# A change to a kernel

A Trainium2 kernel in Tile for eight cores. Each change is traced through the code before it is run; then its result is given, and at the end why.

## The inputs

From the reference program:

~~~python
kernel_name = 'mk_prb_d2_jaxref_r8_865e07'
~~~

The reference program's inputs, by name, type and shape, before any split over the cores:

~~~text
L0_attn_x: bfloat16 [4, 1024, 128]
L0_attn_Wq: bfloat16 [128, 128]
L0_attn_Wk: bfloat16 [128, 128]
L0_attn_Wv: bfloat16 [128, 128]
L0_attn_Wo: bfloat16 [128, 128]
L0_attn_q_scale: bfloat16 [16]
L0_attn_k_scale: bfloat16 [16]
L0_ffn_router_w: bfloat16 [128, 8]
L0_ffn_router_b: bfloat16 [8]
L0_ffn_w1: bfloat16 [8, 128, 512]
L0_ffn_b1: bfloat16 [8, 512]
L0_ffn_w2: bfloat16 [8, 512, 128]
L0_ffn_b2: bfloat16 [8, 128]
L1_attn_ln_g: bfloat16 [128]
L1_attn_ln_b: bfloat16 [128]
L1_attn_W_in: bfloat16 [128, 640]
L1_attn_b_in: bfloat16 [640]
L1_attn_W_out: bfloat16 [256, 128]
L1_attn_b_out: bfloat16 [128]
L1_attn_gamma_q: bfloat16 [128]
L1_attn_beta_q: bfloat16 [128]
L1_attn_gamma_k: bfloat16 [128]
L1_attn_beta_k: bfloat16 [128]
L1_ffn_phi: bfloat16 [128, 64, 32]
L1_ffn_W: bfloat16 [64, 128, 128]
L1_ffn_b: bfloat16 [64, 128]
~~~

## The kernel

This version passes the check below. Parts that the changes do not touch are left out, as marked.

~~~python
from contextlib import ExitStack
import numpy as np
import ml_dtypes
import concourse.bass as bass
import concourse.tile as tile
from concourse import mybir
BF = mybir.dt.bfloat16
F32 = mybir.dt.float32
I32 = mybir.dt.int32
U32 = mybir.dt.uint32
OP = mybir.AluOpType
AF = mybir.ActivationFunctionType
AX = mybir.AxisListType
ET = mybir.EngineType
G8 = [list(range(8))]
# ... lines 16 to 87 left out
def kernel(tc, ins, outs):
# ... lines 89 to 91 left out
    par = pid % 2
    bat = pid // 2
# ... lines 94 to 98 left out
    with ExitStack() as ctx:
        W = ctx.enter_context(tc.sbuf_pool(name="W", bufs=1))
        sm = ctx.enter_context(tc.sbuf_pool(name="sm", bufs=1))
        eps5 = W.tile([128, 1], F32, name="eps5")
# ... lines 103 to 112 left out
        ident = cA[:, 0:128]
# ... lines 114 to 146 left out
        ones1 = W.tile([128, 128], BF, name="ones1")
# ... lines 148 to 153 left out
        bout = W.tile([128, 128], BF, name="bout")
        binv = W.tile([1, 256], BF, name="binv")
        phi = W.tile([128, 2048], BF, name="phi")
# ... lines 157 to 173 left out
        kT = W.tile([128, 1024], BF, name="kT")
# ... lines 175 to 181 left out
        gT = W.tile([8, 512], BF, name="gT")
# ... lines 183 to 195 left out
        def squares(src, i):
            sq = W.tile([128, 4, 128], BF, name=f"sq{i}")
            nc.vector.tensor_tensor(sq[:], src, src, OP.mult)
            nc.vector.tensor_reduce(ssq[:, 64 * i : 64 * i + 64], sq[:].rearrange("p a (h e) -> p (a h) e", e=8), AX.X, OP.add)
        def scaled(eng, src, dst, i):
            eng.tensor_tensor(
                dst.rearrange("p t (h e) -> p t h e", e=8),
                src.rearrange("p t (h e) -> p t h e", e=8),
                fac[:, 64 * i : 64 * i + 64].rearrange("p (t h) -> p t h", h=16).unsqueeze(3).broadcast_to([128, 4, 16, 8]),
                OP.mult,
            )
        def values(half):
            for s in range(4):
                c0 = 16 * (s % 2)
                nc.gpsimd.tensor_copy(
# ... lines 211 to 221 stand in the diff
            else:
                (nc.vector if eng == "v" else nc.gpsimd).tensor_scalar(qTm[:, h, :], qT[:], cF[:, h : h + 1], None, OP.mult)
        def router_a():
            for t in range(4):
                nc.vector.max(m8[:, t, :], lg[:, t, :])
# ... lines 227 to 229 left out
            nc.vector.tensor_tensor(lg[:], lg[:], m8[:, :, 0:1].broadcast_to([128, 4, 8]), OP.subtract)
            nc.scalar.activation(lg[:], lg[:], AF.Exp)
        def router_b():
            for j in range(2):
                nc.vector.tensor_tensor(
                    kp[:, j, :, :],
                    cF[:, 16:24].unsqueeze(1).broadcast_to([128, 4, 8]),
                    ixf[:, :, j : j + 1].broadcast_to([128, 4, 8]),
                    OP.is_equal,
                )
            nc.vector.tensor_tensor(kp[:, 0], kp[:, 0], kp[:, 1], OP.add)
            nc.vector.tensor_tensor(lg[:], lg[:], kp[:, 0], OP.mult)
            nc.vector.tensor_reduce(gs[:], lg[:], AX.X, OP.add)
        def router_c():
            nc.vector.reciprocal(gs[:], gs[:])
            nc.vector.tensor_tensor(gate[:], lg[:], gs[:].unsqueeze(2).broadcast_to([128, 4, 8]), OP.mult)
# ... lines 246 to 254 left out
        with tc.psum_pool(name="ps0", bufs=1) as ps0:
            nc.scalar.preload_act_table_set("natural_log_exp_and_others")
            wps = ps0.tile([128, 512], BF, name="wps")
            for j in range(4):
                nc.tensor.transpose(wps[:, j * 128 : j * 128 + 128], wraw[:, j, :], ident)
# ... lines 260 to 320 left out
            for i in range(3):
                nc.tensor.transpose(mps[:, i, :], m3b[:, i, :], ident)
            qps = ps0.tile([128, 512], BF, name="wps")
            for t in range(4):
                nc.tensor.transpose(qps[:, t * 128 : t * 128 + 128], q2[:, t, :], ident)
# ... lines 326 to 328 left out
            keys(ps0, "pps", 0)
            qmask(0)
            qmask(8)
            m16 = sm.tile([16, 3], F32, name="m16")
            nc.vector.tensor_reduce(m16[:], mps[:], AX.X, OP.max)
            nc.vector.tensor_tensor(m16[:, 1:2], m16[:, 1:2], m16[:, 2:3], OP.max)
            okh = sm.tile([16, 1], BF, name="okh")
            nc.vector.tensor_scalar(okh[:], m16[:, 1:2], m16[:, 0:1], ULIM, OP.mult, OP.is_le)
            okp = ps0.tile([128, 1], F32, name="qp")
            nc.tensor.matmul(okp[:], ones1[0:16, :], okh[:], start=True, stop=True)
            qmask(4, "a")
            qmask(12, "a")
            nc.vector.tensor_copy(mask[:].rearrange("p (a f) -> p a f", a=2), cA[:, 128:256].rearrange("p (a f) -> p a f", a=2)[:, bass.ds(par, 1), :].broadcast_to([128, 2, 64]))
            nc.vector.tensor_scalar(nshift[:], okp[:], 15.5, -1e30, OP.is_lt, OP.mult)
            nc.vector.tensor_scalar(nshift[:], nshift[:], -SHIFT, None, OP.add)
# ... lines 344 to 351 left out
        for s in range(4):
            pairs.append((1, [(s, 4, 0, 256), (s, 7, 256, 64), (s, 5, 320, 192)], [(0, 64), (256, 128)]))
        pairs.append((1, [(s, 6, 128 * s, 128) for s in range(4)], "quad"))
        for s in range(4):
# ... lines 356 to 362 stand in the diff
                psA = c2.enter_context(tc.psum_pool(name="psA", bufs=1))
                hp = c2.enter_context(tc.sbuf_pool(name="hp", bufs=3))
                pp = c2.enter_context(tc.sbuf_pool(name="pp", bufs=5))
                if safe:
# ... lines 367 to 370 left out
                    nc.vector.tensor_copy(amask[:].rearrange("p (a f) -> p a f", a=1), cS[:, 0:128].rearrange("p (a f) -> p a f", a=2)[:, bass.ds(par, 1), :])
                    tmask = sp_.tile([128, 256], BF, name="tmask")
                    nc.vector.tensor_copy(tmask[:].rearrange("p (a f) -> p a f", a=1), cS[:, 128:640].rearrange("p (a f) -> p a f", a=2)[:, bass.ds(par, 1), :])
                    mrow = sp_.tile([128, 4, 16], BF, name="mrow")
                    for t in range(4):
                        for h in range(16):
                            S = psS.tile([128, 2, 512], F32, name="S")
                            nk = 256 * (t + 1)
                            for b in range((nk + 511) // 512):
                                n = min(512, nk - 512 * b)
                                last = 512 * b + n == nk
                                nc.tensor.matmul(
                                    S[:, b, 0:n], qTm[:, h, 128 * t : 128 * t + 128], kT[:, 512 * b : 512 * b + n],
                                    start=True, stop=not last, skip_group_check=True,
                                )
                                if last:
                                    nc.tensor.matmul(S[:, b, n - 256 : n], ident, tmask[:], start=False, stop=True, skip_group_check=True)
                            mx = hp.tile([128, 1], F32, name="mx")
                            nc.vector.tensor_reduce(mx[:], S[:].rearrange("p b f -> p (b f)")[:, 0:nk], AX.X, OP.max)
                            nc.vector.tensor_scalar(mrow[:, t, h : h + 1], mx[:], -1.0, None, OP.mult)
                    nm = sp_.tile([16, 512], BF, name="nm")
                    mp = psA.tile([16, 512], BF, name="h")
                    for t in range(4):
                        nc.tensor.transpose(mp[:, 128 * t : 128 * t + 128], mrow[:, t, :], ident)
                    nc.vector.tensor_copy(nm[:], mp[:])
# ... lines 396 to 401 left out
                def scores(pr, jp):
                    half, segs, diag = pr
                    end = 256 * (half + 1)
                    S = psS.tile([128, 2, 512], F32, name="S")
                    P = pp.tile([128, 2, 512], BF, name="P")
# ... lines 407 to 427 left out
                def masks(diag, P, eng=None):
                    if diag == "quad":
                        for b in range(2):
                            v = P[:, b, :].rearrange("p (s f) -> p s f", s=4)[:, :, 0:64]
                            nc.vector.tensor_tensor(v, v, mask[:, 0:64].unsqueeze(1).broadcast_to([128, 4, 64]), OP.mult)
                    else:
                        for o, n in diag:
                            v = P[:, :, o : o + n]
                            (nc.gpsimd if eng and not o else nc.vector).tensor_tensor(v, v, mask[:, 0:n].unsqueeze(1).broadcast_to([128, 2, n]), OP.mult)
                def pv(pr, Ps):
# ... lines 438 to 440 left out
                    for s, kb, off, n in segs:
                        for j in range(4):
                            st = (half, j) not in started
                            started.add((half, j))
                            nc.tensor.matmul(
                                ND[half][32 * j : 32 * j + 32, s // 2, 256 - n : 256],
                                vz[:, kb, s, 32 * j : 32 * j + 32], Ps[j % 2][:, j // 2, off : off + n],
                                start=st, stop=False, tile_position=(0, 32 * j), skip_group_check=True,
# ... lines 449 to 451 left out
                def moe_h(m):
                    e, c = m // 4, m % 4
                    hps = psA.tile([128, 512], F32, name=hname())
                    nc.tensor.matmul(hps[:], w1[:, e, c * 128 : c * 128 + 128], xno[:], start=True, stop=True)
                    hs[m] = hp.tile([128, 512], BF, name="hsb")
                    nc.vector.tensor_scalar(hs[m][:], hps[:], prm[:, m : m + 1], 0.0, OP.add, OP.max)
                def moe_y(m):
                    e, c = m // 4, m % 4
                    if c == 0:
                        ypt[0] = psA.tile([128, 4, 128], F32, name="y")
                    y = ypt[0]
                    for t in range(4):
                        nc.tensor.matmul(y[:, t, :], hs[m][:, 128 * t : 128 * t + 128], w2[:, e, c, :], start=(c == 0 and t == 0), stop=(c == 3), skip_group_check=True)
                    if c == 3:
                        ge = gate[:, :, e : e + 1].broadcast_to([128, 4, 128])
                        if e == 7:
                            for t in range(4):
                                nc.vector.scalar_tensor_tensor(xm[:, t, :], y[:, t, :], gate[:, t, 7:8], xm[:, t, :], OP.mult, OP.add)
                        else:
                            tmp = hp.tile([128, 4, 128], F32, name="ytmp")
                            nc.vector.tensor_tensor(tmp[:], y[:], ge, OP.mult)
                            if e == 0:
                                nc.gpsimd.tensor_tensor(
                                    xm[:].rearrange("r t (o d) -> r t o d", o=1),
                                    tmp[:].rearrange("r t (o d) -> r t o d", o=1),
                                    x_sb[:, :, bass.ds(par, 1), :],
                                    OP.add,
                                )
                            else:
                                nc.gpsimd.tensor_tensor(xm[:], xm[:], tmp[:], OP.add)
                mq = [0]
                def moe_unit():
                    m = mq[0]
# ... lines 485 to 493 stand in the diff
                    nd[half] = sm.tile([128, 2, 256], BF, name=f"nd{half}")
                    nc.scalar.copy(nd[half][:], ND[half][:])
                def norm_b(half):
                    if not half:
                        both = psA.tile([128, 2, 256], F32, name="h")
                        dn[half] = [both[:, 0, :], both[:, 1, :]]
                    else:
                        dn[half] = [psA.tile([128, 256], F32, name=n)[:] for n in ("y", "h")]
                    for i in (1, 0):
                        for x in range(2):
                            nc.tensor.matmul(
                                dn[half][i], cB[:, (2 * i + x) * 128 : (2 * i + x) * 128 + 128], nd[half][:, x, :],
                                start=(x == 0 and (i == 1 or half == 1)), stop=True, skip_group_check=True,
                            )
                    dc[half] = sm.tile([128, 256], F32, name=f"dc{half}")
                    nc.vector.tensor_scalar(dc[half][:], dn[half][1], DLO, DHI, OP.max, OP.min)
                    rl[half] = sm.tile([128, 256], F32, name=f"rl{half}")
                    nc.scalar.activation(rl[half][:], dc[half][:], AF.Ln, scale=LNS)
                    nc.scalar.activation(rl[half][:], rl[half][:], AF.Exp, scale=-1.0)
                def norm_c(half):
                    nc.vector.scalar_tensor_tensor(attnT[:, 256 * half : 256 * half + 256], dn[half][0], LNS, rl[half][:], OP.mult, OP.mult)
                def norm_d(half):
                    g1 = sm.tile([128, 256], BF, name=f"g1{half}")
                    nc.vector.tensor_scalar(g1[:], dc[half][:], DLO * 2, None, OP.is_gt)
                    nc.vector.scalar_tensor_tensor(g1[:], dc[half][:], DHI / 2, g1[:], OP.is_lt, OP.mult)
                    nc.vector.tensor_reduce(gsm[:, half : half + 1], g1[:], AX.X, OP.min)
                if not safe:
                    moe_unit()
                prev = None
                last = None
                for i, pr in enumerate(pairs):
                    Ps = []
                    for jp in range(2):
                        slot = 2 * i + jp
                        hn[1] = slot
                        Ps.append(scores(pr, jp))
                        if slot == 13:
                            norm_b(0)
                        elif slot == 14:
                            norm_c(0)
                        elif slot == 15:
                            pass
                        else:
# ... lines 537 to 543 stand in the diff
                                    qmask(h, e)
                            if slot == 0:
                                router_a()
                            if slot == 1:
                                router_b()
                            if slot == 2:
                                router_c()
                            if slot == 5:
                                keys(psA, hname(), 1)
                            if slot == 7:
# ... lines 554 to 564 stand in the diff
                                nc.gpsimd.tensor_copy(phio[:], phi[:, bass.ds(pid * 256, 256)])
                    if prev is not None:
                        pv(*prev)
                    prev = (pr, Ps)
                    if i == 5:
                        norm_a(0)
                    if i == 7 and not safe:
                        norm_d(0)
                while mq[0] <= 32 and not safe:
                    moe_unit()
                wo = {}
                def out_mm(half):
                    wo[half] = psA.tile([128, 2, 256], F32, name=f"ND{half}")
                    for u in range(2):
                        t = 2 * half + u
                        nc.tensor.matmul(wo[half][:, u, 0:128], gT[:, 128 * t : 128 * t + 128], b2[:], start=(u == 0), stop=False, skip_group_check=True)
                    for u in range(2):
                        t = 2 * half + u
                        nc.tensor.matmul(wo[half][:, u, 0:128], attnT[:, 128 * t : 128 * t + 128], wT[:, 384:512], start=False, stop=True, skip_group_check=True)
                mv = {}
                def out_add(half):
                    hs = slice(2 * half, 2 * half + 2)
                    nc.vector.tensor_tensor(x1[:, hs, :], xm[:, hs, :], wo[half][:, :, 0:128], OP.add)
                    st = sm.tile([128, 2, 6], F32, name=f"l1{half}_s")
                    for u in range(2):
                        nc.vector.bn_stats(st[:, u, :], x1[:, 2 * half + u, :])
                    mv[half] = st
# ... lines 592 to 611 stand in the diff
                pv(*prev)
                norm_a(1)
# ... lines 614 to 654 stand in the diff
                    return XA[t // 2][:, R, 256 + 128 * (t % 2) : 384 + 128 * (t % 2)]
                EB = TW.tile([128, 16, 512], BF, name="EB")
                fin = TW.tile([128, 4, 128], F32, name="fin")
                osb = [TW.tile([128, 2, 128], BF, name=f"osb{h}") for h in range(2)]
                psE = ct.enter_context(tc.psum_pool(name="psE", bufs=2))
                psL = ct.enter_context(tc.psum_pool(name="psL", bufs=1))
                psG = ct.enter_context(tc.psum_pool(name="psG", bufs=1))
                gcount = [0]
                def gname():
                    gcount[0] += 1
                    return f"g{gcount[0] % 2}"
                dp = ct.enter_context(tc.sbuf_pool(name="dp", bufs=4))
# ... lines 667 to 675 stand in the diff
                        for u in range(2):
                            S = psE.tile([128, 2, 512], F32, name="E")
                            for b in range(2):
                                o = 1024 * u + 512 * b
                                nc.tensor.matmul(S[:, b, :], XP[t // 2][:, 128 * (t % 2) : 128 * (t % 2) + 128], phi[:, o : o + 512], start=True, stop=True)
                            nc.vector.tensor_reduce(mm[:, u : u + 1], S[:].rearrange("p b f -> p (b f)"), AX.X, OP.max)
                        mr = dp.tile([128, 1], F32, name="mr")
                        nc.vector.tensor_tensor(mr[:], mm[:, 0:1], mm[:, 1:2], OP.max)
                        mb = dp.tile([128, 1], BF, name="mb")
# ... lines 685 to 698 stand in the diff
                    S = psE.tile([128, 4, 256], F32, name="E")
                    for b in range(4):
                        nc.tensor.matmul(S[:, b, :], xt(2 * b + p, t), phio[:], start=(b % 2 == 0), stop=True, skip_group_check=True)
                    E = dp.tile([128, 4, 256], BF, name="EA")
                    if safe:
                        SS = gp.tile([128, 4, 256], F32, name="SS")
                        nc.vector.tensor_copy(SS[:], S[:])
                        m2 = gp.tile([128, 2, 256], F32, name="m2")
                        nc.vector.tensor_tensor(m2[:], SS[:, 0:2, :], SS[:, 2:4, :], OP.max)
                        m1 = gp.tile([128, 256], F32, name="m1")
                        nc.vector.tensor_tensor(m1[:], m2[:, 0, :], m2[:, 1, :], OP.max)
                        nc.vector.tensor_tensor(SS[:], SS[:], m1[:].unsqueeze(1).broadcast_to([128, 4, 256]), OP.subtract)
                        nc.scalar.activation(E[:], SS[:], AF.Exp)
                    else:
                        nc.scalar.activation(E[:], S[:], AF.Exp)
                    Es[mt] = E
                def ea_sum(mt):
                    s1 = psG.tile([128, 256], F32, name=gname())
                    for b in range(4):
                        nc.tensor.matmul(s1[:], ident, Es[mt][:, b, :], start=(b == 0), stop=(b == 3))
                    r1 = dp.tile([128, 256], BF, name="r1")
                    l1 = dp.tile([128, 256], F32, name="l1")
                    nc.scalar.activation(l1[:], s1[:], AF.Ln)
                    nc.scalar.activation(r1[:], l1[:], AF.Exp, scale=-1.0)
                    Dms[mt] = dp.tile([128, 4, 256], BF, name="Dm")
                    nc.vector.tensor_tensor(Dms[mt][:], Es[mt][:], r1[:].unsqueeze(1).broadcast_to([128, 4, 256]), OP.mult)
                sl = [psL.tile([128, 2, 256], F32, name=f"sl{i}") for i in range(2)]
                def ea_slots(mt):
                    p, t = (mt // 2) % 2, 2 * (mt // 4) + mt % 2
                    for b in range(4):
                        nc.tensor.matmul(
                            sl[b // 2][:, b % 2, :], xk(2 * b + p, t), Dms[mt][:, b, :],
                            start=(mt == 0 and b % 2 == 0), stop=(mt == 7), skip_group_check=True,
                        )
                xo = gp.tile([128, 4, 128], BF, name="xo")
                xs = [XP[t // 2][:, 256 + 128 * (t % 2) : 384 + 128 * (t % 2)] for t in range(4)] + [xo[:, t, :] for t in range(4)]
                st2 = gp.tile([128, 8, 6], F32, name="st2")
                rs2 = gp.tile([128, 8], F32, name="rs2")
                wg = gp.tile([128, 640], BF, name="wg")
                lnb = gp.tile([128, 1], BF, name="lnb")
                bcol = gp.tile([128, 3], F32, name="bcol")
                bv = gp.tile([1, 256], BF, name="bv")
                gqs = gp.tile([128, 2], F32, name="gqs")
                xn2 = gp.tile([128, 8, 128], BF, name="xn2")
                xT2 = gp.tile([128, 1024], BF, name="xT2")
                kTg = gp.tile([128, 1024], BF, name="kTg")
# ... lines 745 to 758 stand in the diff
                    for t in range(4 * g, 4 * g + 4):
                        nc.vector.bn_stats(st2[:, t, :], xs[t])
                    mvs[g] = ln_finish(nc, gp, st2[:, 4 * g : 4 * g + 4, :], 4, f"l2{g}", 0.0)
                def g_rs(g):
                    r = rs2[:, 4 * g : 4 * g + 4]
                    nc.scalar.activation(r, mvs[g][1][:], AF.Ln, bias=eps5[:])
                    nc.scalar.activation(r, r, AF.Exp, scale=-0.5)
                def g_norm(g):
                    for t in range(4 * g, 4 * g + 4):
                        u = t - 4 * g
                        nc.vector.tensor_scalar(xn2[:, t, :], xs[t], mvs[g][0][:, u : u + 1], rs2[:, t : t + 1], OP.subtract, OP.mult)
                def g_trans(g):
                    xT2p = psG.tile([128, 512], BF, name=gname())
# ... lines 772 to 781 stand in the diff
                nc.vector.tensor_scalar(gqs[:], prm[:, 39:41], 1.0 / 1024, None, OP.mult)
                for k in range(8):
                    ea_logits(k)
                    if k > 0:
                        ea_sum(k - 1)
                    if k > 2:
# ... lines 788 to 794 stand in the diff
                        nc.vector.tensor_tensor(bcol[:, 0:2], bps[:, 0:2], prm[:, 32:34], OP.add)
                        nc.vector.tensor_tensor(bcol[:, 2:3], bps[:, 2:3], prm[:, 36:37], OP.add)
                    if k == 2:
                        bvp = psG.tile([1, 256], F32, name=gname())
                        nc.tensor.matmul(bvp[:], lnb[:], win[:, 256:512], start=True, stop=True)
                        nc.vector.tensor_tensor(bv[:], bvp[:], binv[:], OP.add)
                    if k == 3:
                        g_stats(1)
                    if k == 4:
# ... lines 804 to 810 stand in the diff
                nc.scalar.preload_act_table_set("silu_and_others")
                def z_mm(h):
                    zp = psG.tile([128, 512], F32, name=gname())
                    nc.tensor.matmul(zp[:], wg[:, 512:640], xT2[:, h * 512 : h * 512 + 512], start=True, stop=True)
                    z = gp.tile([128, 512], BF, name=f"z{h}")
                    nc.scalar.activation(z[:], zp[:], AF.Silu, bias=bcol[:, 2:3])
                    return z
                def v_mm(g):
                    vp = psE.tile([128, 4, 256], F32, name="E")
                    for u in range(4):
                        k = 4 * g + u
                        nc.tensor.matmul(vp[:, u, :], ones1[0:1, :], bv[:], start=(u % 2 == 0), stop=False, skip_group_check=True)
                        nc.tensor.matmul(vp[:, u, :], xT2[:, k * 128 : k * 128 + 128], wg[:, 256:512], start=False, stop=True, skip_group_check=True)
                    nc.scalar.activation(vg[:, 4 * g : 4 * g + 4, :], vp[:], AF.Silu)
                def u_mm():
# ... lines 826 to 831 stand in the diff
                ea_slots(6)
                ea_slots(7)
                slT = TW.tile([128, 4, 256], BF, name="slT")
                nc.vector.tensor_copy(slT[:, 0:2, :], sl[0][:])
                nc.scalar.copy(slT[:, 2:4, :], sl[1][:])
                v_mm(0)
                yp = [psL.tile([128, 4, 128], F32, name=f"sl{i}") for i in range(2)]
                for i in range(2):
                    for n in range(8):
                        for b in range(2):
                            g = n % 4
                            nc.tensor.matmul(
                                yp[i][32 * g : 32 * g + 32, 2 * b + n // 4, :], slT[:, 2 * i + b, n * 32 : n * 32 + 32], fw[:, n, :],
                                start=(n < 4 and b == 0), stop=False, tile_position=(0, 32 * g), skip_group_check=True,
                            )
                for i in range(2):
                    for b in range(2):
                        for h in range(2):
                            nc.tensor.matmul(yp[i][:, 2 * b + h, :], cB[0:8, 512 + 128 * h : 640 + 128 * h], fbr[:], start=False, stop=True, skip_group_check=True)
# ... lines 851 to 860 stand in the diff
                nc.vector.tensor_copy(yv[:, 2:4, 1, :, 0:128], yv[:, 2:4, 0, :, 0:128])
                with tc.collective(replica_groups=G8, shared_outs=[yall[:]], sems=1) as cc:
                    (ry,) = cc.sems
                    i3 = cc.remote_dma_broadcast_einops(
# ... lines 865 to 876 stand in the diff
                    nc.vector.tensor_copy(gi[:], gc[:])
                A = TW.tile([128, 8, 512], BF, name="XA1")
                op = [psL.tile([128, 512], F32, name=f"sl{h}") for h in range(2)]
# ... lines 880 to 886 stand in the diff
                            t = 2 * half + u
                            nc.tensor.matmul(
                                cps[half][:, u, 0:129], EB[:, c, t * 128 : t * 128 + 128],
# ... lines 890 to 907 stand in the diff
                    for h in range(2):
                        cq = slice(256 * q, 256 * q + 256)
                        nc.vector.tensor_tensor(gg[:, h, cq], op[h][:, cq], uT[:, h, cq], OP.mult)
                gws = {}
                def gw_mm(q):
                    gws[q] = psE.tile([128, 2, 128], F32, name="E")
                    for u in range(2):
# ... lines 915 to 921 stand in the diff
                gw_mm(1)
                comb(1, range(8, 16))
                rrec = gp.tile([128, 4], F32, name="rrec")
                every = [TW.tile([128, 2, 8, 128], BF, name=n) for n in ("XA0", "every1")]
                for half in range(2):
                    hs = slice(2 * half, 2 * half + 2)
                    nc.vector.tensor_tensor(fin[:, hs, :], x1[:, hs, :], gws[half][:], OP.add)
                    nc.vector.reciprocal(rrec[:, hs], cps[half][:, :, 128:129].rearrange("p u o -> p (u o)"))
                    for t in (2 * half, 2 * half + 1):
                        nc.vector.scalar_tensor_tensor(osb[half][:, t % 2, :], cps[half][:, t % 2, 0:128], rrec[:, t : t + 1], fin[:, t, :], OP.mult, OP.add)
                with tc.collective(replica_groups=G8, shared_outs=[every[0][:], every[1][:]], sems=2) as cc:
                    incs = [
                        cc.remote_dma_broadcast_einops(every[h][:], osb[h][:], remote_sem=cc.sems[h], repeat="R p t d -> S p t R d")
                        for h in range(2)
                    ]
                    for h in range(2):
                        cc.wait_inc(cc.sems[h], incs[h], acquire=[every[h][:]])
# ... lines 939 to 945 left out
                return gi
        attention(False)
        order.__exit__(None, None, None)
        gi = tail(False)
        cnt = nc.values_load(gi[0:1, 0:1], min_val=0, max_val=128)
# ... lines 951 to 955 left out
~~~

## The check

Each version is built for the chip and then run in the instruction-level simulator with its race detector on. The run must end, and the outputs must be finite and agree with the reference within bounds. A version can fail by a data race, a semaphore race, a deadlock, NaN or inf, wrong values, a read of memory that it has not written, or a refusal by the build. The simulator fills memory that was never written with NaN and refuses most reads of bytes that still belong to an earlier tile. Tile gives a tile its slot at its first write; tiles of one tag take their slots in the order in which the code first writes them, while other ready work may be reordered; a deadlock over slots is found when the kernel is built.

## Change 1, to the kernel above

~~~diff
--- before.py
+++ after.py
@@ -211,11 +211,14 @@
                     vz[:, 4 * half : 4 * half + 4, s, :].rearrange("p k (j c) -> p k j c", c=32)[:, :, :, c0 : c0 + 8],
                     kv[:, 4 * half : 4 * half + 4, 128:256].rearrange("p k (j c) -> p k j c", c=32)[:, :, :, 8 * s : 8 * s + 8],
                 )
-        def keys(pool, tag, half):
+        def keys(pool, tag, half, eng=None):
             kps = pool.tile([128, 512], BF, name=tag)
             for c in range(4):
                 nc.tensor.transpose(kps[:, c * 128 : c * 128 + 128], k2[:, 4 * half + c, :], ident)
-            nc.scalar.copy(kT[:, 512 * half : 512 * half + 512], kps[:])
+            if half:
+                nc.vector.tensor_copy(kT[:, 512:1024], kps[:])
+            else:
+                nc.scalar.copy(kT[:, 0:512], kps[:])
         def qmask(h, eng="v"):
             if eng == "a":
                 nc.scalar.activation(qTm[:, h, :], qT[:], AF.Copy, scale=cF[:, h : h + 1])
@@ -356,7 +359,20 @@
             pairs.append((1, [(s, 2, 0, 256), (s, 3, 256, 256)], []))
         gsm = W.tile([128, 8], F32, name="gsm")
         x1 = W.tile([128, 4, 128], F32, name="x1")
-        XP = [W.tile([128, 516], BF, name=f"XP{h}") for h in range(2)]
+        XP = [W.tile([128, 512], BF, name=f"XP{h}") for h in range(2)]
+        xps1 = {}
+        late = {}
+        def normalise(half, mu1, rs1, pool, name):
+            xps1[half] = pool.tile([128, 256], BF, name=name)
+            for u in range(2):
+                t = 2 * half + u
+                nc.vector.tensor_scalar(XP[half][:, 256 + 128 * u : 384 + 128 * u], x1[:, t, :], mu1[:, u : u + 1], rs1[:, u : u + 1], OP.subtract, OP.mult)
+                nc.tensor.transpose(xps1[half][:, u * 128 : u * 128 + 128], XP[half][:, 256 + 128 * u : 384 + 128 * u], ident)
+        def transposed(half, safe):
+            if safe:
+                nc.vector.tensor_copy(XP[half][:, 0:256], xps1[half][:])
+            else:
+                nc.vector.tensor_scalar(XP[half][:, 0:256], xps1[half][:], gsm[:, 2:3], None, OP.mult)
         def attention(safe):
             with ExitStack() as c2:
                 psS = c2.enter_context(tc.psum_pool(name="psS", bufs=2))
@@ -485,9 +501,11 @@
                     if safe or m > 32:
                         return
                     mq[0] += 1
+                    if m % 4 == 0 and m > 0:
+                        moe_y(m - 1)
                     if m < 32:
                         moe_h(m)
-                    if m > 0:
+                    if m % 4:
                         moe_y(m - 1)
                 nd, dn, rl, dc, g1 = {}, {}, {}, {}, {}
                 def norm_a(half):
@@ -537,7 +555,7 @@
                             moe_unit()
                         if not safe:
                             if last is not None:
-                                masks(*last, eng=slot > 5)
+                                masks(*last, eng=5 < slot < 10)
                             last = (pr[2], Ps[-1])
                             if i < 3:
                                 for h, e in {0: ((5, "a"), (13, "a")), 2: ((6, "a"),), 3: ((14, "a"),), 4: ((11, "v"),), 5: ((7, "v"), (15, "v"))}.get(slot, ()):
@@ -554,11 +572,11 @@
                                 bp2 = psA.tile([128, 64], BF, name=hname())
                                 nc.tensor.transpose(bp2[:], prow[:], ident[0:64, 0:64])
                                 nc.vector.tensor_copy(prm[:, 32:64], bp2[:, 32:64])
-                            if slot == 15:
+                            if slot == 17:
                                 gps = psA.tile([8, 512], BF, name=hname())
                                 for t in range(4):
                                     nc.tensor.transpose(gps[:, t * 128 : t * 128 + 128], gb[:, t, :], ident)
-                                nc.scalar.copy(gT[:], gps[:])
+                                nc.vector.tensor_copy(gT[:], gps[:])
                             if slot == 12:
                                 sqp = hp.tile([128, 2048], BF, name="sqp")
                                 nc.gpsimd.tensor_tensor(sqp[:], phi[:], phi[:], OP.mult)
@@ -592,20 +610,17 @@
                 def out_ln(half):
                     mu1, var1 = ln_finish(nc, sm, mv[half], 2, f"l1{half}", 0.0)
                     rs1 = sm.tile([128, 2], F32, name=f"rs1{half}")
+                    mv[half] = (mu1, rs1)
+                    if half:
+                        late["ln"] = (mu1, var1, rs1)
+                        late["norm_d"] = norm_d
+                        return
                     nc.scalar.activation(rs1[:], var1[:], AF.Ln, bias=eps5[:])
                     nc.scalar.activation(rs1[:], rs1[:], AF.Exp, scale=-0.5)
-                    mv[half] = (mu1, rs1)
-                def out_norm(half):
-                    mu1, rs1 = mv[half]
-                    xp1 = psA.tile([128, 256], BF, name="ND0")
-                    for u in range(2):
-                        t = 2 * half + u
-                        nc.vector.tensor_scalar(XP[half][:, 256 + 128 * u : 384 + 128 * u], x1[:, t, :], mu1[:, u : u + 1], rs1[:, u : u + 1], OP.subtract, OP.mult)
-                        nc.tensor.transpose(xp1[:, u * 128 : u * 128 + 128], XP[half][:, 256 + 128 * u : 384 + 128 * u], ident)
-                    if safe:
-                        nc.vector.tensor_copy(XP[half][:, 0:256], xp1[:])
-                    else:
-                        nc.vector.tensor_scalar(XP[half][:, 0:256], xp1[:], gsm[:, 2:3], None, OP.mult)
+                def out_norm_a(half):
+                    normalise(half, *mv[half], psA, "h" if half else "ND0")
+                def out_norm_b(half):
+                    transposed(half, safe)
                 out_mm(0)
                 if not safe:
                     masks(*last)
@@ -614,41 +629,29 @@
                 out_add(0)
                 norm_b(1)
                 if not safe:
-                    pbp = psA.tile([128, 16], F32, name="y")
+                    pbp = psA.tile([128, 16], F32, name="h")
                     for c in range(16):
                         nc.tensor.matmul(pbp[:, c : c + 1], sqp[:, 128 * c : 128 * c + 128], ones1[:, 0:1], start=(c == 0), stop=True, skip_group_check=True)
                 out_ln(0)
-                for half in range(2):
-                    nc.vector.memset(XP[half][:, 512:516], 1.0)
-                norm_c(1)
-                out_mm(1)
                 if not safe:
                     pg = sm.tile([128, 16], F32, name="pg")
                     nc.vector.tensor_scalar(pg[:], pbp[:], 12.0, None, OP.is_le)
                     pgm = sm.tile([128, 1], BF, name="pgm")
                     nc.vector.tensor_reduce(pgm[:], pg[:], AX.X, OP.min)
-                    pgc = psA.tile([128, 1], F32, name="y")
+                    pgc = psA.tile([128, 1], F32, name="h")
                     nc.tensor.matmul(pgc[:], ones1[:], pgm[:], start=True, stop=True)
-                out_add(1)
+                norm_c(1)
                 if not safe:
                     nc.vector.tensor_scalar(gsm[:, 2:3], pgc[:], 127.5, None, OP.is_gt)
-                out_norm(0)
+                out_mm(1)
+                out_norm_a(0)
+                out_add(1)
+                out_norm_b(0)
                 out_ln(1)
-                if not safe:
-                    norm_d(1)
-                    nc.vector.tensor_reduce(XP[1][:, 512:513], gsm[:, 0:3], AX.X, OP.min)
-                out_norm(1)
         def tail(safe):
             with ExitStack() as ct:
                 TW = ct.enter_context(tc.sbuf_pool(name="TW", bufs=1))
-                XA = [TW.tile([128, 8, 516], BF, name=f"XA{h}") for h in range(2)]
-                with tc.collective(replica_groups=G8, shared_outs=[XA[0][:], XA[1][:]], sems=2) as cc:
-                    incs = [
-                        cc.remote_dma_broadcast_einops(XA[h][:], XP[h][:], remote_sem=cc.sems[h], repeat="R p f -> S p R f")
-                        for h in range(2)
-                    ]
-                    for h in range(2):
-                        cc.wait_inc(cc.sems[h], incs[h], acquire=[XA[h][:]])
+                XA = [TW.tile([128, 8, 512], BF, name=f"XA{h}") for h in range(2)]
                 def xt(R, t):
                     return XA[t // 2][:, R, 128 * (t % 2) : 128 * (t % 2) + 128]
                 def xk(R, t):
@@ -667,9 +670,9 @@
                 gp = ct.enter_context(tc.sbuf_pool(name="gp", bufs=1))
                 order = tc.manual_schedule(engines={ET.PE, ET.Activation, ET.DVE})
                 order.__enter__()
-                if safe:
+                nm = TW.tile([1, 512], BF, name="nmB") if safe else None
+                def row_max():
                     nc.gpsimd.tensor_copy(phio[:], phi[:, bass.ds(pid * 256, 256)])
-                    nm = TW.tile([1, 512], BF, name="nmB")
                     nmp = psG.tile([1, 512], BF, name=gname())
                     for t in range(4):
                         mm = dp.tile([128, 2], F32, name="mm")
@@ -685,14 +688,14 @@
                         nc.vector.tensor_scalar(mb[:], mr[:], -1.0, None, OP.mult)
                         nc.tensor.transpose(nmp[:, 128 * t : 128 * t + 128], mb[:], ident)
                     nc.vector.tensor_copy(nm[:], nmp[:])
-                def eb(c):
-                    S = psE.tile([128, 2, 512], F32, name="E")
-                    for b in range(2):
-                        for h in range(2):
-                            nc.tensor.matmul(S[:, b, 256 * h : 256 * h + 256], phi[:, (2 * c + b) * 128 : (2 * c + b) * 128 + 128], XP[h][:, 0:256], start=(h == 0), stop=not safe, skip_group_check=True)
+                def eb(h, c):
+                    S = psE.tile([128, 4, 256], F32, name="E")
+                    for b in range(4):
+                        o = (4 * c + b) * 128
+                        nc.tensor.matmul(S[:, b, :], phi[:, o : o + 128], XP[h][:, 0:256], start=(b % 2 == 0), stop=not safe, skip_group_check=True)
                         if safe:
-                            nc.tensor.matmul(S[:, b, :], ones1[0:1, :], nm[:], start=False, stop=True, skip_group_check=True)
-                    nc.scalar.activation(EB[:, 2 * c : 2 * c + 2, :], S[:], AF.Exp)
+                            nc.tensor.matmul(S[:, b, :], ones1[0:1, :], nm[:, 256 * h : 256 * h + 256], start=False, stop=True, skip_group_check=True)
+                    nc.scalar.activation(EB[:, 4 * c : 4 * c + 4, 256 * h : 256 * h + 256], S[:], AF.Exp)
                 Es, Ss, Dms = {}, {}, {}
                 def ea_logits(mt):
                     p, t = (mt // 2) % 2, 2 * (mt // 4) + mt % 2
@@ -745,14 +748,9 @@
                 qTg = gp.tile([128, 512], BF, name="qTg")
                 vg = gp.tile([128, 8, 256], BF, name="vg")
                 uT = gp.tile([128, 2, 512], BF, name="uT")
-                for h in range(2):
-                    xw = XP[h][:, 256:512].rearrange("p (t d) -> p t d", t=2)
-                    xq = x1[:, 2 * h : 2 * h + 2, :]
-                    nc.gpsimd.tensor_tensor(xq, xq, xw, OP.add)
-                oth = bat * 2 + (1 - par)
-                for h in range(2):
-                    nc.gpsimd.tensor_copy(xo[:, 2 * h : 2 * h + 2, :].rearrange("p (o t) d -> p o (t d)", o=1), XA[h][:, bass.ds(oth, 1), 256:512])
-                nc.gpsimd.tensor_tensor(x1[:], x1[:], bout[:].unsqueeze(1).broadcast_to([128, 4, 128]), OP.add)
+                ysb = TW.tile([128, 4, 2, 260], BF, name="ysb")
+                yall = TW.tile([128, 8, 260], BF, name="yall")
+                yv = ysb[:].rearrange("p b u (h e) -> p b u h e", h=2)
                 gi = None
                 mvs = {}
                 def g_stats(g):
@@ -772,10 +770,36 @@
                     for t in range(4):
                         nc.tensor.transpose(xT2p[:, t * 128 : t * 128 + 128], xn2[:, 4 * g + t, :], ident)
                     nc.vector.tensor_copy(xT2[:, 512 * g : 512 * g + 512], xT2p[:])
-                eb(0)
+                mu1, var1, rs1 = late["ln"]
+                if not safe:
+                    eb(0, 0)
+                nc.scalar.activation(rs1[:], var1[:], AF.Ln, bias=eps5[:])
+                nc.scalar.activation(rs1[:], rs1[:], AF.Exp, scale=-0.5)
+                normalise(1, mu1, rs1, psG, gname())
+                transposed(1, safe)
+                with tc.collective(replica_groups=G8, shared_outs=[XA[0][:], XA[1][:]], sems=2) as cc:
+                    incs = [
+                        cc.remote_dma_broadcast_einops(XA[h][:], XP[h][:], remote_sem=cc.sems[h], repeat="R p f -> S p R f")
+                        for h in range(2)
+                    ]
+                    for h in range(2):
+                        cc.wait_inc(cc.sems[h], incs[h], acquire=[XA[h][:]])
+                for h in range(2):
+                    xw = XP[h][:, 256:512].rearrange("p (t d) -> p t d", t=2)
+                    xq = x1[:, 2 * h : 2 * h + 2, :]
+                    nc.gpsimd.tensor_tensor(xq, xq, xw, OP.add)
+                oth = bat * 2 + (1 - par)
+                for h in range(2):
+                    nc.gpsimd.tensor_copy(xo[:, 2 * h : 2 * h + 2, :].rearrange("p (o t) d -> p o (t d)", o=1), XA[h][:, bass.ds(oth, 1), 256:512])
+                nc.gpsimd.tensor_tensor(x1[:], x1[:], bout[:].unsqueeze(1).broadcast_to([128, 4, 128]), OP.add)
+                nc.gpsimd.memset(yv[:, :, :, :, 128:130], 1.0)
+                if safe:
+                    row_max()
+                    eb(0, 0)
                 g_stats(0)
+                eb(0, 1)
                 g_rs(0)
-                eb(1)
+                eb(0, 2)
                 g_norm(0)
                 nc.vector.tensor_scalar(wg[:], win[:], prm[:, 37:38], None, OP.mult)
                 nc.vector.tensor_copy(lnb[:], prm[:, 38:39])
@@ -788,7 +812,15 @@
                         ea_slots(k - 3)
                     if k == 0:
                         g_trans(0)
+                    if k == 6 and not safe:
+                        fl = sm.tile([128, 1], BF, name="fl")
+                        nc.vector.tensor_reduce(fl[:], gsm[:, 0:3], AX.X, OP.min)
+                        nc.vector.tensor_copy(
+                            ysb[:].rearrange("p b u (h e) -> p (b u h) e", h=2)[:, :, 129:130], fl[:].unsqueeze(1).broadcast_to([128, 16, 1])
+                        )
                     if k == 1:
+                        if not safe:
+                            late["norm_d"](1)
                         bps = psG.tile([128, 4], F32, name=gname())
                         for j, o in enumerate((0, 128, 512)):
                             nc.tensor.matmul(bps[:, j : j + 1], win[:, o : o + 128], lnb[:], start=(j == 0), stop=True, skip_group_check=True)
@@ -804,7 +836,7 @@
                         g_rs(1)
                     if k == 5:
                         g_norm(1)
-                    if k == 6:
+                    if k == 7:
                         g_trans(1)
                 ea_sum(7)
                 ea_slots(5)
@@ -826,6 +858,7 @@
                     up = psE.tile([128, 2, 512], F32, name="E")
                     for h in range(2):
                         nc.tensor.matmul(up[:, h, :], wg[:, h * 128 : h * 128 + 128], xT2[:, 0:512], start=True, stop=True)
+                    for h in range(2):
                         nc.scalar.activation(uT[:, h, :], up[:, h, :], AF.Silu, bias=bcol[:, h : h + 1])
                 z0 = z_mm(0)
                 z1 = z_mm(1)
@@ -851,10 +884,6 @@
                 nc.vector.tensor_scalar(kTg[:, 0:512], z0[:], prm[:, 41:42], prm[:, 42:43], OP.mult, OP.add)
                 nc.vector.tensor_scalar(qTg[:], z0[:], gqs[:, 0:1], gqs[:, 1:2], OP.mult, OP.add)
                 nc.vector.tensor_scalar(kTg[:, 512:1024], z1[:], prm[:, 41:42], prm[:, 42:43], OP.mult, OP.add)
-                ysb = TW.tile([128, 4, 2, 260], BF, name="ysb")
-                yall = TW.tile([128, 8, 260], BF, name="yall")
-                yv = ysb[:].rearrange("p b u (h e) -> p b u h e", h=2)
-                nc.gpsimd.memset(yv[:, :, :, :, 128:130], 1.0)
                 nc.vector.tensor_copy(yv[:, 0:2, 0, :, 0:128], yp[0][:].rearrange("p (b h) e -> p b h e", b=2))
                 nc.scalar.copy(yv[:, 2:4, 0, :, 0:128], yp[1][:].rearrange("p (b h) e -> p b h e", b=2))
                 nc.vector.tensor_copy(yv[:, 0:2, 1, :, 0:128], yv[:, 0:2, 0, :, 0:128])
@@ -865,12 +894,18 @@
                         yall[:], ysb[:].rearrange("p b u f -> p (b u) f"), remote_sem=ry, rearrange="R p S f -> S p R f"
                     )
                     cc.wait_inc(ry, i3, acquire=[yall[:]])
+                sps = {}
+                def sp_mm(k, name):
+                    sps[k] = psG.tile([128, 512], F32, name=name)
+                    nc.tensor.matmul(sps[k][:], kTg[:, k * 128 : k * 128 + 128], qTg[:], start=True, stop=True)
+                sp_mm(0, "g0")
+                sp_mm(1, "g1")
                 v_mm(1)
                 u_mm()
                 nc.scalar.preload_act_table_set("natural_log_exp_and_others")
                 if not safe:
                     gm = sm.tile([128, 1], BF, name="gm")
-                    nc.vector.tensor_reduce(gm[:], XA[1][:, :, 512:513].rearrange("p r o -> p (r o)"), AX.X, OP.min)
+                    nc.vector.tensor_reduce(gm[:], yall[:, :, 129:130].rearrange("p r o -> p (r o)"), AX.X, OP.min)
                     gc = psG.tile([1, 1], F32, name=gname())
                     nc.tensor.matmul(gc[:], gm[:], ones1[:, 0:1], start=True, stop=True)
                     gi = W.tile([1, 1], I32, name="gi")
@@ -880,7 +915,7 @@
                 def op_mm(k):
                     for h in range(2):
                         nc.tensor.matmul(op[h][:], vg[:, k, h * 128 : h * 128 + 128], A[:, k, :], start=(k == 0), stop=(k == 7))
-                cps = [psG.tile([128, 2, 256], F32, name="g1"), None]
+                cps = [None, None]
                 def comb(half, cs):
                     for c in cs:
                         for u in range(2):
@@ -890,18 +925,23 @@
                                 yall[:, c // 2, (c % 2) * 130 : (c % 2) * 130 + 129],
                                 start=(c == 0 and u == 0), stop=(c == 15), skip_group_check=True,
                             )
+                def square(k):
+                    rl = gp.tile([128, 512], BF, name=f"rl{k % 2}")
+                    nc.vector.tensor_scalar(rl[:], sps[k][:], 0.0, None, OP.max)
+                    nc.vector.tensor_tensor(A[:, k, :], rl[:], rl[:], OP.mult)
+                ebs = [(0, 3), (1, 0), (1, 1), (1, 2), (1, 3)]
                 for k in range(8):
-                    sp = psG.tile([128, 512], F32, name="g0")
-                    nc.tensor.matmul(sp[:], kTg[:, k * 128 : k * 128 + 128], qTg[:], start=True, stop=True)
-                    rl = gp.tile([128, 512], BF, name=f"rl{k % 2}")
-                    nc.vector.tensor_scalar(rl[:], sp[:], 0.0, None, OP.max)
-                    nc.vector.tensor_tensor(A[:, k, :], rl[:], rl[:], OP.mult)
-                    if k < 6:
-                        eb(2 + k)
+                    square(k)
+                    if k == 1:
+                        cps[0] = psG.tile([128, 2, 256], F32, name="g1")
+                    if 0 < k < 7:
+                        sp_mm(k + 1, "g0")
+                    if k < 5:
+                        eb(*ebs[k])
                     if k > 0:
                         op_mm(k - 1)
-                    if k > 1:
-                        comb(0, (2 * k - 4, 2 * k - 3))
+                    if 1 < k < 6:
+                        comb(0, range(4 * k - 8, 4 * k - 4))
                 op_mm(7)
                 gg = gp.tile([128, 2, 512], BF, name="gg")
                 for q in range(2):
@@ -915,7 +955,6 @@
                         t = 2 * q + u
                         for h in range(2):
                             nc.tensor.matmul(gws[q][:, u, :], gg[:, h, t * 128 : t * 128 + 128], wout[:, h, :], start=(h == 0 and u == 0), stop=(h == 1), skip_group_check=True)
-                comb(0, range(12, 16))
                 gw_mm(0)
                 cps[1] = psG.tile([128, 2, 256], F32, name="g0")
                 comb(1, range(0, 8))
~~~

### Trace

Step 1. The hunks, in order.
- `keys`: adds an unused `eng`; half 1 copies `kps` to `kT[:, 512:1024]` on VectorE, half 0 stays on ScalarE.
- `XP` loses 4 columns (516 to 512). `xps1`, `late`, `normalise` and `transposed` are new at outer level.
- `moe_unit`: for m = 4, 8, …, 28, `moe_y(m - 1)` goes before `moe_h(m)`.
- `masks` eng range; `gT` transposes move to slot 17, copied by VectorE.
- `out_ln(1)` stops before the Ln/Exp and leaves `late["ln"]`, `late["norm_d"]`.
- End of attention: `pbp`, `pgc` move from tag "y" to "h"; `norm_c(1)`, `out_mm(1)` and others are reordered; the half-1 normalise leaves.
- Tail: the XA broadcast moves behind `normalise(1, …)`. `row_max` becomes a function. `eb(h, c)` covers 4 chunks of one half. `ysb`, `yall` and the memset move up.
- The flag travels in column 129 of `ysb`/`yall`, not in column 512 of `XP`/`XA`.
- `g_trans(1)` moves to k == 7; `u_mm` splits its loop.
- `sp_mm(0, "g0")` and `sp_mm(1, "g1")` are issued before `v_mm(1)`. The loop over k gets `square`, later `sp_mm` calls, a late `cps[0]`, and a new schedule for `eb` and `comb`.

Step 2. `keys`: is a VectorE copy of a bf16 PSUM tile legal? The Trainium skill's PSUM page lets VectorE read any dtype at a multiple of its element size, and the write goes to SBUF. Legal. The halves 0:512 and 512:1024 together cover `kT`.

Step 3. `moe_unit`. m = 0: `moe_h(0)` only. m = 1: `moe_h(1)`, `moe_y(0)`. m = 4: `moe_y(3)`, `moe_h(4)`. m = 32: `moe_y(31)` only. Each `hs[m]` is written before its `moe_y`, and each m reaches `moe_y` exactly once.

Step 4. Slot 17. Does the loop reach it? The printed appends alone give 4 + 1 + 4 = 9 pairs, so i = 8, jp = 1 is slot 17.

Step 5. Tag "h" at the end of attention. `norm_b(1)` puts `dn[1][1]` in "h", whose last reader is the `dc` `tensor_scalar` inside `norm_b`. `pbp` follows, read by the `pg` line; `pgc` follows that, read by the `gsm[:, 2:3]` line. Each reader stands before the next tile's first write. `dn[1][0]` in "y" is read by `norm_c(1)`, and no later "y" is printed. `xps1[0]` takes "ND0" after `out_add(0)` has read `wo[0]`. No cycle here.

Step 6. Deferred values. `mu1, var1, rs1` and `dc[1]` come from `sm`, which outlives attention's pools. `transposed(1, False)` reads `gsm[:, 2:3]`, written before `out_mm(1)`. Columns 0 and 1 are written by `norm_d(0)` (i == 7) and `late["norm_d"](1)` (k == 1), before `fl` at k == 6. All of `gsm[:, 0:3]` has a writer before its read.

Step 7. Flag column. The memset writes 128:130 of each group of 130 in `ysb`; the DVE copy replaces index 129 in 16 groups. The later `yv` copies touch only 0:128. `comb` reads 129 columns per group, so 0..128, and index 129 stays apart. `gm` reads `yall[:, :, 129:130]`, 8 values per partition, after `cc.wait_inc(ry, …)`. Shapes and writers agree.

Step 8. `eb` against `comb`. Before the loop: (0,0), (0,1), (0,2). Then (0,3) at k = 0, (1,0) at k = 1, (1,3) at k = 4. `comb(0, …)` runs at k = 2..5 over 0..3, 4..7, 8..11, 12..15, only on half 0's columns. `comb(1, …)` comes after `op_mm(7)`. Every EB block is written first.

Step 9. psG, bufs=1, tags g0 and g1: one slot each. `gcount` in the tail, not safe, starting at 0:
- `normalise(1, …)`: 1, g1. `g_trans(0)`: 2, g0.
- k = 1: `ea_sum(0)` 3, g1; `bps` 4, g0. k = 2: `ea_sum(1)` 5, g1; `bvp` 6, g0.
- k = 3..6: `ea_sum` 7, 8, 9, 10 (g1, g0, g1, g0).
- k = 7: `ea_sum(6)` 11, g1; `g_trans(1)` 12, g0. `ea_sum(7)`: 13, g1.
- `z0`: 14, g0. `z1`: 15, g1.

Then, by literal name, `sps[0]` takes g0 and `sps[1]` takes g1, once the Silu reads of `zp` have finished. Next in program order comes `gc = psG.tile([1, 1], F32, name=gname())`, count 16, g0.

Step 10. Can `gc` get its slot? g0 holds `sps[0]`. The reader of `sps[0]` is in `square(0)`: `nc.vector.tensor_scalar(rl[:], sps[k][:], 0.0, None, OP.max)`, in the loop over k, after the `if not safe:` block. So `nc.tensor.matmul(gc[:], …)` waits for that VectorE instruction.

Does VectorE reach it without `gc`? Between `gc` and the loop stands `nc.vector.tensor_copy(gi[:], gc[:])`, on VectorE, which waits for the `gc` matmul. `order = tc.manual_schedule(engines={ET.PE, ET.Activation, ET.DVE})` was entered near the top of the tail, and no exit is printed before this place, so VectorE's sequence is the code's: `gm` reduce, `gi` copy, `square(0)`. The Trainium skill's PSUM page calls the VectorE queue strict FIFO, so the chip does not swap them either.

The cycle: `gc` matmul → release of `sps[0]` → `square(0)` on VectorE → behind the `gi` copy → `gc` matmul.

Step 11. Would another parity break it? On g1, `gc` would wait for `sps[1]`, read by `square(1)`, later still on VectorE. The cycle holds for either tag. A second buffer is excluded by `bufs=1`. Before the change, `sp` was first written inside the loop and `cps[0]` (g1) was not written until k = 2, both after the `gi` copy; the hoisted `sp_mm` pair created the hold.

Step 12. The rest of the loop. `sp_mm(2, "g0")` at k = 1 follows `square(0)`; `cps[0]` takes g1 after `square(1)`; `sp_mm(7)` is issued at k = 6 and read at k = 7; `cps[1]` takes g0 after it. These orders close.

Space: `XA` shrinks from 8256 to 8192 bytes per partition and `A` still fits that tag. `ysb` and `yall` keep their sizes.

Step 13. Weighing. The only fault followed to an end is the slot cycle on g0. It lies on the normal path `tail(False)`, depends on no data, and is present in every schedule that keeps the manual order. A slot deadlock is found when the kernel is built, so it would be met before any simulated value. What remains uncertain is the exact strictness of `manual_schedule`, whose body is not shown: were VectorE free to lift `square(0)` over the `gi` copy, the cycle would open. The forecast is a deadlock.

Verdict before the run: it deadlocks (chance of passing: 6 in 100).

### Result

The version deadlocked.

~~~text
concourse.bass_interp.DeadlockException: Deadlock detected!
Tile g0_1778 (needed by I-1779, InstMatmult from kernel.py::910) is waiting for a slot of tag 'g0' (without tag= or offset=, a tile's tag is its name) of pool 'psG' (bufs=1); all of that tag's slots are held by g0_1756.
If the tiles on a line above must be live at the same time, raise bufs= for their tag or give some of them another tag.
Core 0, ins I-1781, InstTensorCopy from kernel.py::912 deadlocked waiting for instruction I-1779, InstMatmult from kernel.py::910 to complete in instruction I-1781
Core 0, ins I-1786, InstTensorScalarPtr from kernel.py::930 deadlocked waiting for instruction I-1781, InstTensorCopy from kernel.py::912 to start in instruction I-1786
Core 0, ins I-1787, InstTensorTensor from kernel.py::931 deadlocked waiting for instruction I-1786, InstTensorScalarPtr from kernel.py::930 to complete in instruction I-1787
Core 0, ins I-1789, InstMatmult from kernel.py::695 deadlocked waiting for instruction I-1779, InstMatmult from kernel.py::910 to start in instruction I-1789
Core 0, ins I-1790, InstMatmult from kernel.py::695 deadlocked waiting for instruction I-1789, InstMatmult from kernel.py::695 to start in instruction I-1790
Core 0, ins I-1791, InstMatmult from kernel.py::695 deadlocked waiting for instruction I-1790, InstMatmult from kernel.py::695 to start in instruction I-1791
Core 0, ins I-1792, InstMatmult from kernel.py::695 deadlocked waiting for instruction I-1790, 
~~~

## Trying a fix

Step 10 found this: g0_1778 is `gc`, matmul I-1779; the holder g0_1756 is `sps[0]`. Copy I-1781 waits for I-1779, and `square(0)`'s I-1786 stands behind it. `gc` needs a slot outside `psG`; `psE` keeps the hoisted `sp_mm` pair.

~~~diff
--- before.py
+++ after.py
@@ -907,5 +907,5 @@
                     gm = sm.tile([128, 1], BF, name="gm")
                     nc.vector.tensor_reduce(gm[:], yall[:, :, 129:130].rearrange("p r o -> p (r o)"), AX.X, OP.min)
-                    gc = psG.tile([1, 1], F32, name=gname())
+                    gc = psE.tile([1, 1], F32, name="E")
                     nc.tensor.matmul(gc[:], gm[:], ones1[:, 0:1], start=True, stop=True)
                     gi = W.tile([1, 1], I32, name="gi")
~~~

Tag E has two buffers. `gc` follows `up` and needs the slot of `v_mm(1)`, whose Silu precedes it; `eb(0, 3)` can take the slot of `up`, and `eb(1, 0)` waits for the `gi` copy, which no longer waits for `square(0)`. The tile is smaller than its tag, so the PSUM total stays. A later slot order, a race or the safe path, hidden so far, could still fail; the traced orders make a pass likelier. Chance of passing: 84 in 100.

The patched version passed the check.

The run confirms that the slot cycle is gone. `gc` is made only under `if not safe:`, so the patch changes nothing that `tail(True)` does. The patched version was not run on a chip. The patch cures the fault and keeps the hoisted `sp_mm` pair; `eb(1, 0)` now waits for the `gi` copy. "`gc` needs a slot outside `psG`" is false: placed after `square(7)` and before `cps[1]`, it could use `g0`.

## Why change 1 failed

The deciding rule comes from the kernel check and the code: with one buffer per tag, a new tile's first write waits for the old tile's last reader. Under a fixed engine order that reader must not stand behind an instruction that needs the new tile.

Before the change `gc` was the 15th call, so `g1`, and the `sp` tiles and `cps[0]` were first written after the `gi` copy. The last reader of the tile that held `g1` before `gc` did not stand behind that copy.

On a chip. The build stops while the instructions are being ordered, so no program exists and nothing reaches a chip.

The trace in hindsight. The forecast was right, and by the real cause. Steps 9 and 10 decided it; the recount gives `z0` 14, `z1` 15 and `gc` 16, and the `eb`/`comb` orders and the 8256 and 8192 bytes also hold.

Step 13's doubt about the strictness of `manual_schedule` is settled for this place: I-1786 waits for I-1781 to start, so VectorE kept the written order. Step 11's claim that `g1` would cycle as well is reasoning, not run. Step 4 counts printed appends only; the lines before them are left out, and more pairs would not remove slot 17.

To carry over. When a tile's first write is hoisted, recount the names up to the tile that will need its slot: with one buffer that is the next tile of the tag. Then check that no use of the held tile waits, through data or through a fixed engine order, for an instruction that needs the waiting tile.
